# A change to a kernel

A Trainium2 kernel in raw Bass. Each change is traced through the code before it is run; then its result is given, and at the end why.

## The inputs

The reference program's inputs, by name, type and shape:

~~~text
x: float32 [500, 256]
src: int32 [16500]
dst: int32 [16500]
edge_attr_128: float32 [16500, 128]
edge_attr_64: float32 [16500, 64]
edge_weight: float32 [16500]
L0_gnn_w1: float32 [256, 64]
L0_gnn_b1: float32 [64]
L0_gnn_kw1: float32 [128, 32]
L0_gnn_kb1: float32 [32]
L0_gnn_kw2: float32 [32, 4160]
L0_gnn_kb2: float32 [4160]
L0_gnn_w2: float32 [64, 256]
L0_gnn_b2: float32 [256]
L0_gnn_g_in: float32 [256]
L0_gnn_be_in: float32 [256]
L0_gnn_m_in: float32 [256]
L0_gnn_v_in: float32 [256]
L0_gnn_g_msg: float32 [64]
L0_gnn_be_msg: float32 [64]
L0_gnn_m_msg: float32 [64]
L0_gnn_v_msg: float32 [64]
L0_gnn_g_upd: float32 [64]
L0_gnn_be_upd: float32 [64]
L0_gnn_m_upd: float32 [64]
L0_gnn_v_upd: float32 [64]
L0_gnn_g_out: float32 [256]
L0_gnn_be_out: float32 [256]
L0_gnn_m_out: float32 [256]
L0_gnn_v_out: float32 [256]
L1_gnn_Wq: float32 [256, 256]
L1_gnn_bq: float32 [256]
L1_gnn_Wk: float32 [256, 256]
L1_gnn_bk: float32 [256]
L1_gnn_Wv: float32 [256, 256]
L1_gnn_bv: float32 [256]
L1_gnn_We: float32 [64, 256]
L1_gnn_be: float32 [256]
L1_gnn_bias: float32 [256]
~~~

## The kernel

This version passes the check below. Parts that the changes do not touch are left out, as marked.

~~~python
import concourse.bass as bass
from concourse import mybir
from contextlib import ExitStack
N, E = 500, 16500
D, DE0, DE1 = 256, 128, 64
H0, KH = 64, 32
HEADS, C = 8, 32
EPS = 1e-5
P = 128
NB, NP = 4, 125
A = 2
STEPS = -(-E // (P * A * 2))
GR = 2 * STEPS
# ... lines 14 to 19 stand in the diff
KI = KH + 1
BUF0 = 3
STEPS0 = GR // BUF0
SEGS = 2
SEG = STEPS0 // SEGS
IPS = KI // SEG
XW = KI * WIN
CS = CH * WIN
ROUNDS = -(-N // WIN)
SC = CS // SEGS
PC = 99
NPC = CS // PC
VECS0 = ["g_in", "be_in", "m_in", "v_in", "g_out", "be_out", "m_out", "v_out", "b2"]
VECS1 = ["bq", "bk", "bv", "be", "bias"]
assert N == NB * NP and SC <= 512 and CS % PC == 0 and SEG * SEGS == STEPS0 and BUF0 * STEPS0 == GR and IPS * SEG == KI and A * (XW + WIN) <= 512
F = mybir.dt.float32
FR = mybir.dt.float32r
I32 = mybir.dt.int32
ALU = mybir.AluOpType
ACT = mybir.ActivationFunctionType
AX = mybir.AxisListType.X
class Chain:
    def __init__(self, eng, sem):
        self.eng, self.sem, self.n = eng, sem, 0
# ... lines 44 to 52 left out
def ds(start, size):
    return bass.ds(start, size)
def normalised(nc, eng, ch, sqrt_in, sqrt_done, tiles, xin, hout, n, ready=None):
    mean, var, rs, tmp, sq = tiles
    ch.link(nc.vector.tensor_reduce(mean[:, :], xin[:, :, :], AX, ALU.add))
    ch.link(nc.vector.tensor_scalar(mean[:, :], mean[:, :], 1.0 / D, None, ALU.mult))
    ch.link(nc.vector.tensor_tensor(hout[:, :, :], xin[:, :, :], mean[:, :].unsqueeze(2).to_broadcast([NP, NB, D]), ALU.subtract))
    ch.link(nc.vector.tensor_tensor(sq[:, :, :], hout[:, :, :], hout[:, :, :], ALU.mult))
    ch.link(nc.vector.tensor_reduce(var[:, :], sq[:, :, :], AX, ALU.add))
    nc.vector.tensor_scalar(var[:, :], var[:, :], 1.0 / D, EPS, ALU.mult, ALU.add).then_inc(sqrt_in, 1)
    eng.wait_ge(sqrt_done, n)
    rsqrt_refined(nc, ch, rs[:, :], var[:, :], tmp[:, :])
    ch.link(nc.vector.tensor_tensor(hout[:, :, :], hout[:, :, :], rs[:, :].unsqueeze(2).to_broadcast([NP, NB, D]), ALU.mult))
    last = nc.vector.tensor_scalar(hout[:, :, :], hout[:, :, :], 0.0, None, ALU.max)
    if ready is None:
        ch.link(last)
    else:
        last.then_inc(ready, 1)
def rsqrt_refined(nc, ch, rs, v, tmp):
    ch.wait()
    ch.link(nc.vector.reciprocal(rs, rs))
    ch.link(nc.vector.tensor_tensor(tmp, rs, rs, ALU.mult))
    ch.link(nc.vector.tensor_tensor(tmp, tmp, v, ALU.mult))
    ch.link(nc.vector.tensor_scalar(tmp, tmp, -0.5, 1.5, ALU.mult, ALU.add))
    ch.link(nc.vector.tensor_tensor(rs, rs, tmp, ALU.mult))
def build(nc, a, out):
    mtab = nc.dram_tensor("mtab", [N, 2 * H0], F, kind="Internal").ap()
    qtab = nc.dram_tensor("qtab", [N, D], F, kind="Internal").ap()
    ktab = nc.dram_tensor("ktab", [N + WIN1, 2 * D], F, kind="Internal").ap()
    vtab = nc.dram_tensor("vtab", [N + WIN1, 2 * D], F, kind="Internal").ap()
    eh_d = nc.dram_tensor("eh_d", [P, GR, GE], F, kind="Internal").ap()
    src_d = nc.dram_tensor("src_d", [EP], F, kind="Internal").ap()
    dst_d = nc.dram_tensor("dst_d", [EP], F, kind="Internal").ap()
    lo_i_d = nc.dram_tensor("lo_i_d", [CH], I32, kind="Internal").ap()
    lo_d = nc.dram_tensor("lo_d", [CH], F, kind="Internal").ap()
    span_d = nc.dram_tensor("span_d", [CH], F, kind="Internal").ap()
    node_d = nc.dram_tensor("node_d", [CS], F, kind="Internal").ap()
    ctx = ExitStack()
    with ctx:
        def sb(name, shape, dt=F, c=ctx):
            return c.enter_context(nc.sbuf_tensor(name, shape, dt))
# ... lines 94 to 96 left out
        psum = ctx.enter_context(nc.psum_tensor("psum", [P, 8, 512], F))
        s.psum = psum
        s.ps = [psum[:, i, :] for i in range(8)]
        s.ident = sb("ident", [P, P])
        s.xres = sb("xres", [NP, NB, D])
        s.src_i = sb("src_i", [P, CH], I32)
        s.src_f = sb("src_f", [P, CH])
# ... lines 104 to 110 left out
        s.wn = sb("wn", [P, STEPS])
        s.wn0 = sb("wn0", [P, STEPS])
        s.iota_n = sb("iota_n", [P, N])
        s.iota_w = sb("iota_w", [P, WIN])
        s.nodeid = sb("nodeid", [NP, NB])
# ... lines 116 to 124 left out
        s.QT = sb("QT", [NP, NB, 2, D], FR)
        stage_nodes1(nc, a, s, qtab, ktab, vtab)
        s.alpha = sb("alpha", [P, CH, HEADS])
        s.dstb = sb("dstb", [P, STEPS, P])
# ... lines 129 to 132 left out
def stage_nodes0(nc, a, s, mtab, lo_d, lo_i_d, span_d, node_d, src_d, dst_d, ktab, vtab):
    with ExitStack() as ctx:
        def sb(name, shape, dt=F):
            return ctx.enter_context(nc.sbuf_tensor(name, shape, dt))
        def sem(name):
            return ctx.enter_context(nc.semaphore(name))
# ... lines 139 to 177 left out
        zero = sb("zero_rows", [WIN1, 2 * D])
# ... lines 179 to 202 left out
        def _(sp):
# ... lines 204 to 213 left out
            sp.dma_start(ktab[N:, :], zero[:, :]).then_inc(rows_out, 16)
            sp.dma_start(vtab[N:, :], zero[:, :]).then_inc(rows_out, 16)
            sp.wait_ge(rows_out, 64)
            sp.wait_ge(m_ready, 1)
            sp.dma_start(mtab.rearrange("(b p) d -> p b d", p=NP), Mt[:, :, :].bitcast(F)).then_inc(m_out, 16)
            sp.wait_ge(m_out, 16)
        @block.scalar
        def _(act):
            act.dma_start(dr[:, :, :], a["dst_rows"]).then_inc(dst_in, 16)
            act.dma_start(sr[:, :, :], a["src_rows"]).then_inc(dst_in, 16)
            act.dma_start(s.src_i[:, :], a["src_pc"]).then_inc(edge_in, 16)
# ... lines 225 to 333 left out
        def _(pe):
# ... lines 335 to 338 left out
            for k in range(2):
                for b in range(NB):
                    last = nc.tensor.transpose(s.ps[k][:, b * NP:(b + 1) * NP], s.h[:, b, k * P:(k + 1) * P], s.ident[0:NP, 0:NP])
# ... lines 342 to 344 left out
            for b in range(NB):
                for k in range(2):
                    last = nc.tensor.matmul(s.ps[2][0:NP, b * H0:(b + 1) * H0], s.hT[:, k, b, :], w1[:, k, :],
                                            start=(k == 0), stop=(k == 1))
            last.then_inc(mm_done, 1)
def stage_edges0(nc, a, s, mtab, eh_d):
    with ExitStack() as ctx:
        def sb(name, shape, dt=F):
            return ctx.enter_context(nc.sbuf_tensor(name, shape, dt))
        def sem(name):
            return ctx.enter_context(nc.semaphore(name))
        def each(f, name, *args):
            return [f(f"{name}{u}", *args) for u in range(BUF0)]
        ea = each(sb, "ea", [P, 2, GE])
        hi = each(sb, "ehi", [P, GE])
        eh = each(sb, "eh", [P, GE], FR)
        idx = each(sb, "idx", [P, A], I32)
# ... lines 362 to 366 left out
        X = each(sb, "X", [P, A, 2, KI, WIN], FR)
        Ts = sb("Ts", [P, IPS, H0])
        BT = sb("BT", [P, KI, CS])
        CT = sb("CT", [KI, CS])
        UT = sb("UT", [H0, CS])
        U = sb("U", [PC, NPC, H0])
# ... lines 373 to 376 left out
        idx_ready = sem("idx_ready")
# ... lines 378 to 399 left out
        FREE = BUF0
# ... lines 401 to 441 left out
        def _(pe):
# ... lines 443 to 451 left out
            def turned(r, t, u):
# ... lines 453 to 456 left out
                for c in range(A):
                    last = nc.tensor.transpose(s.ps[3 + u][:, GE + c * KH:GE + (c + 1) * KH], hidT[u][:, c * P:(c + 1) * P], s.ident[0:KH, 0:KH])
# ... lines 459 to 470 left out
            def edges_T(r, n, i, seg, first, last_i):
                for j in range(IPS):
                    last = nc.tensor.matmul(s.ps[6][0:H0, 0:SC], Ts[:, j, :], BT[:, ds(i * IPS + j, 1), ds(seg * SC, SC)].rearrange("p i c -> p (i c)"),
                                            start=(first and j == 0), stop=False)
                last.then_inc(ts_used, 1)
            def step(r, t):
                for u in range(BUF0):
                    turned(r, t + (u + 1) // BUF0, (u + 1) % BUF0)
                    hidden(r, t + (u + 2) // BUF0, (u + 2) % BUF0)
                    sums(r, t, u)
# ... lines 481 to 485 left out
            with pe.Fori(0, rounds(pe)) as r:
# ... lines 487 to 514 left out
                for j in range(NPC):
                    last = nc.tensor.transpose(s.ps[7][0:PC, j * H0:(j + 1) * H0], UT[:, j:CS:NPC], s.ident[0:H0, 0:H0])
# ... lines 517 to 519 left out
                for j in range(NPC):
                    last = nc.tensor.matmul(s.ps[6][0:H0, 0:N], U[:, j, :], sel[:, j, :], start=(j == 0), stop=(j == NPC - 1))
                last.then_inc(upd_done, 1)
                pe.wait_ge(round_done, r + 1)
        @block.scalar
        def _(act):
            act.sem_inc(hidT_kept, FREE)
            act.sem_inc(bt_kept, FREE)
            act.sem_inc(ut_kept, 1)
            def indices(r, t, u):
                for c in range(A):
                    act.wait_ge(mg_in[u][c], (r * STEPS0 + t) * 16)
                nc.scalar.copy(idx[u][:, :], s.src_i[:, ds((t * BUF0 + u) * A, A)]).then_inc(idx_ready, 1)
            def prepare(r, t, u):
                g = t * BUF0 + u
                act.wait_ge(hidT_done, r * GR + g + (FREE + 1))
                act.wait_ge(hid_done, r * GR + g + 1)
                nc.scalar.activation(hidT[u][:, :], s.ps[3 + u][0:KH, 0:GE], ACT.Relu, bias=s.kb1[:, :]).then_inc(hidT_kept, 1)
                act.wait_ge(eh_out[u], (r * STEPS0 + t) * 16)
                act.wait_ge(eh_ready, r * GR + g + 1)
                nc.scalar.activation(eh[u][0:DE1, :], ea[u][0:DE1, 1, :], ACT.Copy)
                nc.scalar.activation(hi[u][DE1:P, :].bitcast(FR), ea[u][DE1:P, 1, :], ACT.Copy).then_inc(hi_ready, 1)
            def keep(r, t, u):
                g = t * BUF0 + u
                act.wait_ge(bt_done, (r * GR + g) * A + (FREE * A + A))
# ... lines 545 to 547 left out
                nc.scalar.activation(CT[:, ds(at, A * WIN)].rearrange("p (c w) -> p c w", c=A),
                                     s.ps[u][0:KI, 0:A * YW].rearrange("p (c y) -> p c y", c=A)[:, :, XW:YW], ACT.Copy).then_inc(bt_kept, 1)
            def load_T(r, v, i):
                act.wait_ge(ts_used, (r * SEGS + v) * SEG + i + 1)
                nc.scalar.copy(Ts[:, :, :], s.T[:, ds(i * IPS, IPS), :]).then_inc(ts_ready, 1)
            def keep_UT(r, v):
                act.wait_ge(ut_done, r * SEGS + v + 1)
                nc.scalar.activation(UT[:, ds(v * SC, SC)], s.ps[6][0:H0, 0:SC], ACT.Copy).then_inc(ut_kept, 1)
            def step(r, t):
                for u in range(BUF0):
                    indices(r, t + 1, u)
                    keep(r, t, u)
                    prepare(r, t + 1, u)
            with act.Fori(0, rounds(act)) as r:
# ... lines 562 to 578 left out
                nc.scalar.activation(U[:, :, :].rearrange("p a j -> p (a j)"), s.ps[7][0:PC, 0:NPC * H0], ACT.Copy).then_inc(u_kept, 1)
                act.wait_ge(round_done, r + 1)
                act.sem_inc(waited_act, 1)
        @block.vector
        def _(ve):
            ve.sem_inc(eh_ready, FREE)
            ve.sem_inc(wh_ready, FREE)
            with ve.Fori(0, rounds(ve)) as r:
                with ve.Fori(0, STEPS0) as t:
                    for u in range(BUF0):
# ... lines 589 to 594 left out
                        ve.wait_ge(hid_done, n + (FREE + 1))
                        nc.vector.tensor_tensor(wh[u][:, :, 0:KH], s.ps[3 + u][:, GE:GE + A * KH].rearrange("p (a i) -> p a i", a=A),
                                                s.w[:, ds(g * A, A)].unsqueeze(2).to_broadcast([P, A, KH]), ALU.mult).then_inc(wh_ready, 1)
                        ve.wait_ge(wh_ready, n + (FREE + 1))
                        nc.vector.tensor_copy(wp[u][:, 0, :, :].bitcast(FR), wh[u][:, :, :]).then_inc(wp_ready, 1)
                        ve.wait_ge(hi_ready, n + 1)
                        nc.vector.tensor_tensor(eh[u][DE1:P, :], ea[u][DE1:P, 1, :], hi[u][DE1:P, :], ALU.subtract).then_inc(eh_ready, 1)
                        ve.wait_ge(wp_ready, n * 2 + 1)
                        nc.vector.tensor_tensor(wp[u][:, 1, :, :].bitcast(FR), wh[u][:, :, :], wp[u][:, 0, :, :], ALU.subtract).then_inc(wp_ready, 1)
                        ve.wait_ge(wp_ready, n * 2 + 2)
                        for c in range(A):
                            nc.vector.tensor_tensor(X[u][:, c, :, :, :], wp[u][:, :, c, :].unsqueeze(3).to_broadcast([P, 2, KI, WIN]),
                                                    mask[u][:, c, :].unsqueeze(1).unsqueeze(1).to_broadcast([P, 2, KI, WIN]),
                                                    ALU.mult).then_inc(x_ready, 1)
                for j in range(NPC):
                    last = nc.vector.tensor_scalar(sel[:, j, :], s.iota_n[0:PC, :], s.node[:, j:j + 1], None, ALU.is_equal)
                last.then_inc(sel_ready, 1)
# ... lines 612 to 615 left out
                nc.vector.tensor_tensor(s.updT[:, :], s.ps[6][0:H0, 0:N], s.updT[:, :], ALU.add).then_inc(round_done, 1)
                ve.wait_ge(round_done, r + 1)
def stage_nodes1(nc, a, s, qtab, ktab, vtab):
    with ExitStack() as ctx:
        def sb(name, shape, dt=F):
            return ctx.enter_context(nc.sbuf_tensor(name, shape, dt))
        def sem(name):
            return ctx.enter_context(nc.semaphore(name))
# ... lines 624 to 631 left out
        W = sb("Wqkv", [P, 2, 3, D])
# ... lines 633 to 655 left out
        def _(sp):
# ... lines 657 to 661 left out
            for i, tab in enumerate((ktab, vtab)):
                sp.wait_ge(kv_ready, i + 1)
                sp.dma_start(tab[0:N, :].rearrange("(b p) d -> p b d", p=NP), kv[:, i, :, :, :].rearrange("p b h d -> p b (h d)")).then_inc(kv_out, 16)
            sp.wait_ge(kv_out, 48)
        @block.scalar
        def _(act):
# ... lines 668 to 671 left out
            for k in range(2):
                act.activation(s.hT[:, k, :, :].rearrange("p b n -> p (b n)"), s.ps[2 + k][:, 0:N], ACT.Copy).then_inc(hT_ready, 1)
            for i in range(2):
                act.wait_ge(sum_ready, i + 1)
                act.activation(kv[:, i, :, 0, :].bitcast(FR), kvf[:, i, :, :], ACT.Copy).then_inc(hi_ready, 1)
        @block.tensor
        def _(pe):
            pe.wait_ge(upd_ready, 1)
            for b in range(NB):
                last = nc.tensor.matmul(s.ps[b // 2][0:NP, (b % 2) * D:(b % 2 + 1) * D], updR[:, b * NP:(b + 1) * NP], s.w2s[:, :],
                                        start=True, stop=True)
            last.then_inc(out0_done, 1)
            pe.wait_ge(h_ready, 1)
            for k in range(2):
                for b in range(NB):
                    last = nc.tensor.transpose(s.ps[2 + k][:, b * NP:(b + 1) * NP], s.h[:, b, k * P:(k + 1) * P], s.ident[0:NP, 0:NP])
                last.then_inc(hT_done, 1)
            pe.wait_ge(hT_ready, 2)
            pe.wait_ge(w_in, 48)
            for i in range(3):
                for b in range(NB):
                    bank = s.ps[(4, 6, 0)[i] + b // 2]
                    for k in range(2):
                        last = nc.tensor.matmul(bank[0:NP, (b % 2) * D:(b % 2 + 1) * D], s.hT[:, k, b, :], W[:, k, i, :],
                                                start=(k == 0), stop=(k == 1))
                last.then_inc(qkv_done, 1)
        @block.vector
        def _(ve):
# ... lines 700 to 702 left out
            ch.link(nc.vector.tensor_tensor(kb[:, :], nv["bk"], nv["be"], ALU.add))
            ve.wait_ge(out0_done, 1)
            for b in range(2):
                ch(nc.vector.tensor_tensor(s.xres[:, 2 * b:2 * b + 2, :], s.ps[b][0:NP, :].rearrange("p (b d) -> p b d", b=2),
                                           s.xres[:, 2 * b:2 * b + 2, :], ALU.add))
            ch.wait()
            normalised(nc, ve, ch, sqrt_in, sqrt_done, (s.mean, s.var, s.rs, s.tmp4, s.sq), s.xres, s.h, 1, h_ready)
            ch.link(nc.vector.tensor_tensor(s.xres[:, :, :], s.xres[:, :, :], nv["bias"].unsqueeze(1).to_broadcast([NP, NB, D]), ALU.add))
            for i, (bias, to, ready) in enumerate(((nv["bq"], qf[:, :, :], q_ready), (kb[:, :], kvf[:, 0, :, :], sum_ready),
                                                   (nv["bv"], kvf[:, 1, :, :], sum_ready))):
                ve.wait_ge(qkv_done, i + 1)
                last = nc.vector.tensor_tensor(to.rearrange("p (a b) d -> p a b d", a=2), s.psum[0:NP, (4, 6, 0)[i]:(6, 8, 2)[i], :].rearrange("p a (b d) -> p a b d", b=2),
                                               bias.unsqueeze(1).unsqueeze(1).to_broadcast([NP, 2, 2, D]), ALU.add).then_inc(ready, 1)
                if i == 0:
                    ve.wait_ge(q_ready, 1)
                    ch.link(nc.vector.tensor_copy(s.QT[:, :, 0, :], qf[:, :, :]))
                    ch(nc.vector.tensor_tensor(s.QT[:, :, 1, :], qf[:, :, :], s.QT[:, :, 0, :].bitcast(F), ALU.subtract))
            for i in range(2):
                ve.wait_ge(hi_ready, i + 1)
                nc.vector.tensor_tensor(kv[:, i, :, 1, :].bitcast(FR), kvf[:, i, :, :], kv[:, i, :, 0, :], ALU.subtract).then_inc(kv_ready, 1)
def stage_scores(nc, a, s, qtab, ktab, eh_d, src_d, dst_d):
    with ExitStack() as ctx:
        def sb(name, shape, dt=F):
# ... lines 726 to 749 stand in the diff
        q_done = sem("q_done")
        q_kept = sem("q_kept")
        key_done = sem("key_done")
        pr_ready = sem("pr_ready")
        alpha_done = sem("alpha_done")
        wp_ready = sem("wp_ready")
        wh_ready = sem("we_hi_ready")
# ... lines 757 to 764 stand in the diff
        def _(sp):
            sp.dma_start(We[0:DE1, :], a["We"]).then_inc(we_in, 16)
            sp.dma_start(We[DE1:P, :], a["We"]).then_inc(we_in, 16)
            chunks = dst_d.rearrange("(t c e) -> c t e", c=2 * A, e=P)
            for c in range(2 * A):
# ... lines 770 to 848 stand in the diff
            ve.wait_ge(wh_ready, 1)
# ... lines 850 to 891 stand in the diff
                nc.vector.tensor_tensor(s.alpha[:, :, :], s.alpha[:, :, :], part_sum[:, :, :], ALU.add).then_inc(round_done, 1)
                ve.wait_ge(round_done, r + 1)
def stage_softmax(nc, a, s):
    with ExitStack() as ctx:
        def sb(name, shape, dt=F):
            return ctx.enter_context(nc.sbuf_tensor(name, shape, dt))
        def sem(name):
            return ctx.enter_context(nc.semaphore(name))
        pm = sb("pm", [P, HEADS])
        am = sb("am", [P, HEADS])
        sm = sb("sm", [P, HEADS])
        masked = sem("masked")
        pm_ready = sem("pm_ready")
# ... lines 905 to 912 left out
        first = E // P
        @block.gpsimd
        def _(pl):
            part = s.alpha[:, first:, :]
            nc.gpsimd.affine_select(out=part, in_=part, compare_op=ALU.is_ge, fill=-3.0e38, base=E - 1 - first * P,
                                    pattern=[[-P, CH - first], [0, HEADS]], channel_multiplier=-1).then_inc(masked, 1)
            pl.wait_ge(pm_ready, 1)
            nc.gpsimd.partition_all_reduce(am[:, :], pm[:, :], P, bass.bass_isa.ReduceOp.max).then_inc(am_ready, 1)
            pl.wait_ge(sm_ready, 1)
            nc.gpsimd.partition_all_reduce(pm[:, :], sm[:, :], P, bass.bass_isa.ReduceOp.add).then_inc(total_ready, 1)
        @block.vector
        def _(ve):
            nc.vector.tensor_copy(s.wn[:, :], s.wn0[:, :])
            nc.vector.tensor_copy(s.start[:, :], s.lo_i[:, :])
            ve.wait_ge(masked, 1)
            nc.vector.tensor_reduce(pm[:, :], by_head, AX, ALU.max).then_inc(pm_ready, 1)
            ve.wait_ge(am_ready, 1)
            nc.vector.tensor_tensor(s.alpha[:, :, :], s.alpha[:, :, :], am[:, :].unsqueeze(1).to_broadcast([P, CH, HEADS]),
                                    ALU.subtract).then_inc(shifted, 1)
            ve.wait_ge(exp_done, 1)
            nc.vector.tensor_reduce(sm[:, :], by_head, AX, ALU.add).then_inc(sm_ready, 1)
            ve.wait_ge(total_ready, 1)
            nc.vector.reciprocal(s.rsum[:, :], pm[:, :]).then_inc(rsum_ready, 1)
        @block.scalar
        def _(act):
            act.wait_ge(shifted, 1)
            act.activation(s.alpha[:, :, :], s.alpha[:, :, :], ACT.Exp, scale=float(C) ** -0.5).then_inc(exp_done, 1)
def stage_values(nc, a, s, vtab, out):
    with ExitStack() as ctx:
        def sb(name, shape, dt=F):
# ... lines 943 to 961 stand in the diff
        ph_ready = sem("ph_ready")
        pl_ready = sem("pl_ready")
        oh_ready = sem("oh2_ready")
        sum_done = sem("sum_done")
        all_done = sem("all_done")
        outT_kept = sem("outT_kept")
        turned = sem("turned")
        zero_ready = sem("zero_ready")
        scaled_ready = sem("scaled_ready")
        res_ready = sem("res_ready")
# ... lines 972 to 992 stand in the diff
            sp.wait_ge(res_out, 16)
        @block.gpsimd
# ... lines 995 to 1059 stand in the diff
                for h in range(2):
                    last = nc.tensor.transpose(s.ps[b][0:NP, h * HALF:(h + 1) * HALF], outT[:, h, b * NP:(b + 1) * NP], s.ident[:, :])
            last.then_inc(turned, 1)
        @block.vector
        def _(ve):
# ... lines 1065 to 1097 stand in the diff
            ve.wait_ge(turned, 1)
            nc.vector.tensor_tensor(scaled[:, :, :].rearrange("p b (h c) -> p b h c", c=C),
                                    s.psum[0:NP, 0:NB, 0:D].rearrange("p b (h c) -> p b h c", c=C),
                                    s.rsum[0:NP, :].unsqueeze(1).unsqueeze(3).to_broadcast([NP, NB, HEADS, C]), ALU.mult).then_inc(scaled_ready, 1)
            ve.wait_ge(scaled_ready, 1)
            nc.vector.tensor_tensor(res[:, :, :], scaled[:, :, :], s.xres[:, :, :], ALU.add).then_inc(res_ready, 1)
def kernel(**inputs):
    import numpy as np
    import concourse.bacc as bacc
    from concourse.bass_utils import run_bass_kernel_spmd
    x = {k: np.ascontiguousarray(v) for k, v in inputs.items()}
    l0 = {k[7:]: v for k, v in x.items() if k.startswith("L0_gnn_")}
    l1 = {k[7:]: v for k, v in x.items() if k.startswith("L1_gnn_")}
# ... lines 1111 to 1114 left out
    src, dst = padded(x["src"], 0), padded(x["dst"], N - 1)
    kw2 = l0["kw2"].reshape(KH, H0 + 1, H0)
    kb2 = l0["kb2"].reshape(1, H0 + 1, H0)
    rows = np.concatenate([kw2, kb2])
    ea128 = padded(x["edge_attr_128"].T, 0).reshape(P, GR, GE)
    ea64 = padded(x["edge_attr_64"].T, 0).reshape(DE1, GR, GE)
    arrays = {
# ... lines 1122 to 1133 left out
        "T": np.ascontiguousarray(rows[:, 1:, :].transpose(2, 0, 1)),
        "T0": np.ascontiguousarray(rows[:, 0, :]),
# ... lines 1136 to 1139 left out
    out = nc.dram_tensor("out", [N, D], F, kind="ExternalOutput").ap()
# ... lines 1141 to 1143 left out
~~~

## The check

Each version is built for the chip and then run in the instruction-level simulator with its race detector on. The run must end, and the outputs must be finite and agree with the reference within bounds. A version can fail by a data race, a semaphore race, a deadlock, NaN or inf, wrong values, a read of memory that it has not written, or a refusal by the build. The simulator fills memory that was never written with NaN and refuses most reads of bytes that still belong to an earlier tile.

## Change 1, to the kernel above

~~~diff
--- before.py
+++ after.py
@@ -14,6 +14,10 @@
 CH = GR * A
 EP = CH * P
 GE = A * P
+BUF1 = 6
+STEPS1 = GR // BUF1
+PAIRS = BUF1 // 2
+BANKS = 3
 WIN = 6
 WIN1 = 16
 R1 = 2 * WIN1
@@ -726,24 +730,24 @@
             return ctx.enter_context(nc.sbuf_tensor(name, shape, dt))
         def sem(name):
             return ctx.enter_context(nc.semaphore(name))
-        def two(f, name, *args):
-            return [f(f"{name}{u}", *args) for u in range(2)]
+        def each(f, name, n, *args):
+            return [f(f"{name}{u}", *args) for u in range(n)]
         We = sb("We", [P, D])
         Wp = sb("Wp", [P, 2, D], FR)
-        eh = two(sb, "eh1", [P, GE], FR)
-        kw = sb("kw", [P, D], FR)
-        mt = sb("mt", [P, P], FR)
+        eh = each(sb, "eh1", BUF1, [P, GE], FR)
+        kw = each(sb, "kwin", PAIRS, [P, D], FR)
+        mt = each(sb, "mt", PAIRS, [P, P], FR)
         srcb = sb("srcb", [NP, STEPS, P])
-        ohT = sb("ohT", [NP, NB, P], FR)
-        idx = two(sb, "idx1", [P, A], I32)
-        qg = two(sb, "qg", [P, A, D])
-        pr = two(sb, "pr", [P, A, D])
+        ohT = each(sb, "ohT", 2, [NP, NB, P], FR)
+        idx = each(sb, "idx1", BUF1, [P, A], I32)
+        qg = each(sb, "qg", BUF1, [P, A, D])
+        pr = each(sb, "pr", 2, [P, A, D])
         part_sum = sb("part_sum", [P, CH, HEADS])
         we_in = sem("we_in")
         rows_in = sem("rows_in")
-        eh_in = two(sem, "eh1_in")
-        kw_in = [[sem(f"kw_in{u}{c}") for c in range(A)] for u in range(2)]
-        qg_in = [[sem(f"qg_in{u}{c}") for c in range(A)] for u in range(2)]
+        eh_in = each(sem, "eh1_in", BUF1)
+        kw_in = [[sem(f"kw_in{u}{c}") for c in range(A)] for u in range(BUF1)]
+        qg_in = [[sem(f"qg_in{u}{c}") for c in range(A)] for u in range(BUF1)]
         idx_ready = sem("idx1_ready")
         mt_ready = sem("mt_ready")
         oh_ready = sem("oh_ready")
@@ -757,8 +761,10 @@
         round_done = sem("round1_done")
         waited = sem("waited1")
         block = ctx.enter_context(nc.Block())
-        FREE = 2
-        PE_Q = (1, A - 1)
+        FREE = BUF1
+        PE_Q = A - 1
+        def past(n, depth):
+            return n + (FREE + 1 - depth)
         def rounds(eng):
             return eng.value_load(s.rounds1[0:1, 0:1], min_val=0, max_val=N // WIN1) + 1
         @block.sync
@@ -770,79 +776,91 @@
                 sp.dma_start(s.dstb[c * R1:(c + 1) * R1, :, :], chunks[c:c + 1, :, :].to_broadcast([R1, STEPS, P])).then_inc(rows_in, 16)
             sp.dma_start(srcb[:, :, :], src_d.rearrange("(t c e) -> c t e", c=2 * A, e=P)[2 * A - 1:2 * A, :, :].to_broadcast([NP, STEPS, P])).then_inc(rows_in, 16)
             with sp.Fori(0, rounds(sp)) as r:
-                with sp.Fori(0, STEPS) as t:
-                    for u in range(2):
-                        g = t * 2 + u
-                        sp.wait_ge(key_done, r * GR + g + 1)
+                with sp.Fori(0, STEPS1) as t:
+                    for u in range(BUF1):
+                        g = t * BUF1 + u
+                        sp.wait_ge(key_done, past(r * GR + g, BUF1))
                         sp.dma_start(eh[u][:, :].bitcast(F), eh_d[:, ds(g, 1), :].rearrange("p g e -> p (g e)")).then_inc(eh_in[u], 16)
                         for c in range(A):
                             first = sp.value_load(s.start[0:1, ds(g * A + c, 1)], min_val=0, max_val=N)
-                            row = (u * A + c) * R1
-                            sp.dma_start(kw[row:row + R1, :].bitcast(F), ktab.rearrange("n (h d) -> (n h) d", h=2)[ds(first * 2, R1), :]).then_inc(kw_in[u][c], 16)
+                            row = (u % 2 * A + c) * R1
+                            sp.dma_start(kw[u // 2][row:row + R1, :].bitcast(F), ktab.rearrange("n (h d) -> (n h) d", h=2)[ds(first * 2, R1), :])\
+                              .then_inc(kw_in[u][c], 16)
                 sp.wait_ge(round_done, r + 1)
         @block.gpsimd
         def _(pl):
             with pl.Fori(0, rounds(pl)) as r:
-                with pl.Fori(0, STEPS) as t:
-                    for u in range(2):
-                        g = t * 2 + u
-                        pl.wait_ge(pr_ready, r * GR + g + 1)
+                with pl.Fori(0, STEPS1) as t:
+                    for u in range(BUF1):
+                        g = t * BUF1 + u
+                        pl.wait_ge(pr_ready, past(r * GR + g, BUF1))
                         pl.wait_ge(idx_ready, r * GR + g + 1)
                         pl.sem_inc(waited, 1)
                         for c in range(A):
-                            if (u, c) != PE_Q:
+                            if (u % 2, c) != (1, PE_Q):
                                 pl.indirect_dma_start(qg[u][:, c, :], None, qtab, bass.IndirectOffsetOnAxis(idx[u][:, c:c + 1], 0))\
                                   .then_inc(qg_in[u][c], 16)
         @block.scalar
         def _(act):
-            def prepare(r, t, u):
-                g = t * 2 + u
-                act.wait_ge(pr_ready, r * GR + g + 1)
-                nc.scalar.copy(idx[u][:, :], s.src_i[:, ds(g * A, A)]).then_inc(idx_ready, 1)
+            AHEAD = BUF1 - 2
+            def indices(r, t, u):
+                act.wait_ge(pr_ready, past(r * GR + t * BUF1 + u, BUF1))
+                nc.scalar.copy(idx[u][:, :], s.src_i[:, ds((t * BUF1 + u) * A, A)]).then_inc(idx_ready, 1)
+            def keep_queries(r, t, u):
+                g = t * BUF1 + u
+                act.wait_ge(q_done, (r * STEPS + t * PAIRS) + (u // 2 + 3))
+                act.wait_ge(pr_ready, past(r * GR + g, BUF1))
+                nc.scalar.activation(qg[u][:, PE_Q, :], s.ps[6 + u // 2 % 2][:, 0:D], ACT.Copy).then_inc(q_kept, 1)
+            def step(r, t, last=False):
+                for u in range(BUF1):
+                    if not last or u + AHEAD < BUF1:
+                        indices(r, t + (u + AHEAD) // BUF1, (u + AHEAD) % BUF1)
+                    if u % 2:
+                        keep_queries(r, t, u)
+            act.sem_inc(q_kept, 2)
             with act.Fori(0, rounds(act)) as r:
-                prepare(r, 0, 0)
-                prepare(r, 0, 1)
-                with act.Fori(0, STEPS - 1) as t:
-                    prepare(r, t + 1, 0)
-                    act.wait_ge(q_done, r * STEPS + t + 1)
-                    nc.scalar.activation(qg[1][:, A - 1, :], s.ps[4][:, 0:D], ACT.Copy).then_inc(q_kept, 1)
-                    prepare(r, t + 1, 1)
-                act.wait_ge(q_done, r * STEPS + STEPS)
-                act.wait_ge(pr_ready, r * GR + GR)
-                nc.scalar.activation(qg[1][:, A - 1, :], s.ps[4][:, 0:D], ACT.Copy).then_inc(q_kept, 1)
+                for u in range(AHEAD):
+                    indices(r, 0, u)
+                with act.Fori(0, STEPS1 - 1) as t:
+                    step(r, t)
+                step(r, STEPS1 - 1, True)
         @block.tensor
         def _(pe):
             pe.sem_inc(key_done, FREE)
+            pe.sem_inc(q_done, 2)
             pe.wait_ge(wp_ready, 1)
-            def queries(r, t):
-                pe.wait_ge(oh_ready, r * STEPS + t + 1)
-                pe.wait_ge(q_kept, r * STEPS + t)
+            def queries(r, t, v):
+                n = r * STEPS + t * PAIRS + v
+                pe.wait_ge(oh_ready, n + 1)
+                pe.wait_ge(q_kept, n + 1)
                 for b in range(NB):
                     for part in range(2):
-                        last = nc.tensor.matmul(s.ps[4][:, 0:D], ohT[:, b, :], s.QT[:, b, part, :],
+                        last = nc.tensor.matmul(s.ps[6 + v % 2][:, 0:D], ohT[v % 2][:, b, :], s.QT[:, b, part, :],
                                                 start=(b == 0 and part == 0), stop=(b == NB - 1 and part == 1))
                 last.then_inc(q_done, 1)
             def keys(r, t, u):
-                g = t * 2 + u
-                pe.wait_ge(eh_in[u], (r * STEPS + t) * 16 + 16)
-                pe.wait_ge(mt_ready, r * GR + g + 1)
-                pe.wait_ge(pr_ready, r * GR + g + 1)
+                n = r * GR + t * BUF1 + u
+                pe.wait_ge(eh_in[u], (r * STEPS1 + t) * 16 + 16)
+                pe.wait_ge(mt_ready, n + 1)
+                pe.wait_ge(pr_ready, past(n, BANKS))
                 for c in range(A):
                     for part in range(2):
-                        nc.tensor.matmul(s.ps[u * A + c][:, 0:D], eh[u][:, c * P:(c + 1) * P], Wp[:, part, :], start=(part == 0), stop=False)
+                        nc.tensor.matmul(s.ps[u % BANKS * A + c][:, 0:D], eh[u][:, c * P:(c + 1) * P], Wp[:, part, :], start=(part == 0), stop=False)
                 for c in range(A):
-                    row = (u * A + c) * R1
-                    pe.wait_ge(kw_in[u][c], (r * STEPS + t) * 16 + 16)
-                    last = nc.tensor.matmul(s.ps[u * A + c][:, 0:D], mt[row:row + R1, :], kw[row:row + R1, :], start=False, stop=True)
+                    row = (u % 2 * A + c) * R1
+                    pe.wait_ge(kw_in[u][c], (r * STEPS1 + t) * 16 + 16)
+                    last = nc.tensor.matmul(s.ps[u % BANKS * A + c][:, 0:D], mt[u // 2][row:row + R1, :], kw[u // 2][row:row + R1, :], start=False, stop=True)
                 last.then_inc(key_done, 1)
             with pe.Fori(0, rounds(pe)) as r:
-                with pe.Fori(0, STEPS) as t:
-                    keys(r, t, 0)
-                    queries(r, t)
-                    keys(r, t, 1)
+                with pe.Fori(0, STEPS1) as t:
+                    for v in range(PAIRS):
+                        queries(r, t, v)
+                        keys(r, t, 2 * v)
+                        keys(r, t, 2 * v + 1)
         @block.vector
         def _(ve):
             ve.sem_inc(pr_ready, FREE)
+            ve.sem_inc(alpha_done, 2)
             ve.wait_ge(we_in, 32)
             nc.vector.tensor_copy(Wp[:, 0, :], We[:, :]).then_inc(wh_ready, 1)
             nc.vector.memset(s.alpha[:, :, :], 0.0)
@@ -850,42 +868,51 @@
             nc.vector.tensor_tensor(Wp[:, 1, :], We[:, :], Wp[:, 0, :].bitcast(F), ALU.subtract).then_inc(wp_ready, 1)
             ve.wait_ge(rows_in, 16 * (2 * A + 1))
             def masks(r, t, u):
-                g = t * 2 + u
-                rows = slice(u * A * R1, (u + 1) * A * R1)
-                ve.wait_ge(key_done, r * GR + g + 1)
-                nc.vector.tensor_scalar(mt[rows, :], s.dstb[rows, ds(t, 1), :].rearrange("p t e -> p (t e)"), s.wn[rows, ds(t, 1)], None,
-                                        ALU.is_equal).then_inc(mt_ready, 1)
-            def one_hot(r, t):
-                ve.wait_ge(q_done, r * STEPS + t)
+                n = r * GR + t * BUF1 + u
+                rows = slice(u % 2 * A * R1, (u % 2 + 1) * A * R1)
+                ve.wait_ge(key_done, past(n, BUF1))
+                nc.vector.tensor_scalar(mt[u // 2][rows, :], s.dstb[rows, ds(t * PAIRS + u // 2, 1), :].rearrange("p t e -> p (t e)"),
+                                        s.wn[rows, ds(t * PAIRS + u // 2, 1)], None, ALU.is_equal).then_inc(mt_ready, 1)
+            def one_hot(r, t, v):
+                ve.wait_ge(q_done, r * STEPS + t * PAIRS + v + 1)
                 for b in range(NB):
-                    last = nc.vector.tensor_scalar(ohT[:, b, :], srcb[:, ds(t, 1), :].rearrange("p t e -> p (t e)"), s.nodeid[:, b:b + 1], None, ALU.is_equal)
+                    last = nc.vector.tensor_scalar(ohT[v % 2][:, b, :], srcb[:, ds(t * PAIRS + v, 1), :].rearrange("p t e -> p (t e)"),
+                                                   s.nodeid[:, b:b + 1], None, ALU.is_equal)
                 last.then_inc(oh_ready, 1)
             def scores(r, t, u):
-                g = t * 2 + u
+                g = t * BUF1 + u
                 for c in range(A):
-                    if (u, c) != PE_Q:
-                        ve.wait_ge(qg_in[u][c], (r * STEPS + t) * 16 + 16)
-                if u:
-                    ve.wait_ge(q_kept, r * STEPS + t + 1)
-                ve.wait_ge(key_done, r * GR + g + (FREE + 1))
-                nc.vector.tensor_tensor(pr[u][:, :, :], s.psum[:, u * A:(u + 1) * A, 0:D], qg[u][:, :, :], ALU.mult).then_inc(pr_ready, 1)
-                ve.wait_ge(pr_ready, r * GR + g + (FREE + 1))
+                    if (u % 2, c) != (1, PE_Q):
+                        ve.wait_ge(qg_in[u][c], (r * STEPS1 + t) * 16 + 16)
+                    else:
+                        ve.wait_ge(q_kept, (r * STEPS + t * PAIRS) + (u // 2 + 3))
+                ve.wait_ge(key_done, past(r * GR + g, 0))
+                ve.wait_ge(alpha_done, r * GR + g + 1)
+                nc.vector.tensor_tensor(pr[u % 2][:, :, :], s.psum[:, u % BANKS * A:(u % BANKS + 1) * A, 0:D], qg[u][:, :, :], ALU.mult).then_inc(pr_ready, 1)
+            def add(r, t, u):
+                g = t * BUF1 + u
+                ve.wait_ge(pr_ready, past(r * GR + g, 0))
                 nc.vector.tensor_reduce(part_sum[:, ds(g * A, A), :].rearrange("p a h -> p (a h)"),
-                                        pr[u][:, :, :].rearrange("p a (h c) -> p (a h) c", c=C), AX, ALU.add).then_inc(alpha_done, 1)
+                                        pr[u % 2][:, :, :].rearrange("p a (h c) -> p (a h) c", c=C), AX, ALU.add).then_inc(alpha_done, 1)
+            def ahead(r, t, v):
+                masks(r, t, 2 * v)
+                masks(r, t, 2 * v + 1)
+                one_hot(r, t, v)
+            def pair(r, t, v, more=True):
+                scores(r, t, 2 * v)
+                if more:
+                    ahead(r, t + (v + 1) // PAIRS, (v + 1) % PAIRS)
+                add(r, t, 2 * v)
+                scores(r, t, 2 * v + 1)
+                add(r, t, 2 * v + 1)
             with ve.Fori(0, rounds(ve)) as r:
-                masks(r, 0, 0)
-                one_hot(r, 0)
-                masks(r, 0, 1)
-                with ve.Fori(0, STEPS - 1) as t:
-                    ve.wait_ge(alpha_done, r * GR + t * 2)
-                    scores(r, t, 0)
-                    masks(r, t + 1, 0)
-                    one_hot(r, t + 1)
-                    scores(r, t, 1)
-                    masks(r, t + 1, 1)
-                scores(r, STEPS - 1, 0)
-                scores(r, STEPS - 1, 1)
-                ve.wait_ge(alpha_done, r * GR + GR)
+                ahead(r, 0, 0)
+                with ve.Fori(0, STEPS1 - 1) as t:
+                    for v in range(PAIRS):
+                        pair(r, t, v)
+                for v in range(PAIRS):
+                    pair(r, STEPS1 - 1, v, v < PAIRS - 1)
+                ve.wait_ge(alpha_done, r * GR + GR + 2)
                 nc.vector.memset(Wp[:, :, :].bitcast(F), 0.0)
                 nc.vector.tensor_scalar(s.wn[:, :], s.wn[:, :], float(WIN1), None, ALU.add)
                 nc.vector.tensor_scalar(s.start[:, :], s.start[:, :], float(WIN1), float(N), ALU.add, ALU.min)
@@ -943,19 +970,19 @@
             return ctx.enter_context(nc.sbuf_tensor(name, shape, dt))
         def sem(name):
             return ctx.enter_context(nc.semaphore(name))
-        def two(f, name, *args):
-            return [f(f"{name}{u}", *args) for u in range(2)]
-        vw = sb("vw", [P, D], FR)
-        mt = sb("mt2", [P, P], FR)
-        pv = two(sb, "pv", [P, A, D])
-        ph = two(sb, "ph", [P, A, D], FR)
-        pl_ = two(sb, "pl", [P, A, D], FR)
-        oh = two(sb, "oh", [P, A, N], FR)
+        def each(f, name, n, *args):
+            return [f(f"{name}{u}", *args) for u in range(n)]
+        vw = each(sb, "vwin", PAIRS, [P, D], FR)
+        mt = each(sb, "mtv", PAIRS, [P, P], FR)
+        pv = each(sb, "pv_", BANKS, [P, A, D])
+        ph = each(sb, "ph_", BANKS, [P, A, D], FR)
+        pl_ = each(sb, "pl_", BANKS, [P, A, D], FR)
+        oh = each(sb, "oh_", BANKS, [P, A, N], FR)
         zero = sb("zero", [P, N])
         outT = sb("outT", [P, 2, N])
         scaled = sb("scaled", [NP, NB, D])
         res = sb("res", [NP, NB, D])
-        vw_in = [[sem(f"vw_in{u}{c}") for c in range(A)] for u in range(2)]
+        vw_in = [[sem(f"vw_in{u}{c}") for c in range(A)] for u in range(BUF1)]
         mt_ready = sem("mt2_ready")
         vg_done = sem("vg_done")
         pv_ready = sem("pv_ready")
@@ -972,21 +999,24 @@
         res_out = sem("res_out")
         round_done = sem("round2_done")
         block = ctx.enter_context(nc.Block())
-        FREE = 2
+        FREE = BUF1
         HALF = D // 2
+        def past(n, depth):
+            return n + (FREE + 1 - depth)
         def rounds(eng):
             return eng.value_load(s.rounds1[0:1, 0:1], min_val=0, max_val=N // WIN1) + 1
         @block.sync
         def _(sp):
             with sp.Fori(0, rounds(sp)) as r:
-                with sp.Fori(0, STEPS) as t:
-                    for u in range(2):
-                        g = t * 2 + u
-                        sp.wait_ge(vg_done, r * GR + g + 1)
+                with sp.Fori(0, STEPS1) as t:
+                    for u in range(BUF1):
+                        g = t * BUF1 + u
+                        sp.wait_ge(vg_done, past(r * GR + g, BUF1))
                         for c in range(A):
                             first = sp.value_load(s.start[0:1, ds(g * A + c, 1)], min_val=0, max_val=N)
-                            row = (u * A + c) * R1
-                            sp.dma_start(vw[row:row + R1, :].bitcast(F), vtab.rearrange("n (h d) -> (n h) d", h=2)[ds(first * 2, R1), :]).then_inc(vw_in[u][c], 16)
+                            row = (u % 2 * A + c) * R1
+                            sp.dma_start(vw[u // 2][row:row + R1, :].bitcast(F), vtab.rearrange("n (h d) -> (n h) d", h=2)[ds(first * 2, R1), :])\
+                              .then_inc(vw_in[u][c], 16)
                 sp.wait_ge(round_done, r + 1)
             sp.wait_ge(res_ready, 1)
             sp.dma_start(out.rearrange("(b p) d -> p b d", p=NP), res[:, :, :]).then_inc(res_out, 16)
@@ -995,65 +1025,67 @@
         def _(pl):
             pl.sem_inc(pl_ready, FREE)
             with pl.Fori(0, rounds(pl)) as r:
-                with pl.Fori(0, STEPS) as t:
-                    for u in range(2):
-                        g = t * 2 + u
-                        pl.wait_ge(ph_ready, r * GR + g + (FREE + 1))
-                        pl.wait_ge(sum_done, r * GR + g + 1)
-                        nc.gpsimd.tensor_tensor(pl_[u][:, :, :], pv[u][:, :, :], ph[u][:, :, :].bitcast(F), ALU.subtract).then_inc(pl_ready, 1)
+                with pl.Fori(0, STEPS1) as t:
+                    for u in range(BUF1):
+                        n = r * GR + t * BUF1 + u
+                        b = u % BANKS
+                        pl.wait_ge(ph_ready, past(n, 0))
+                        pl.wait_ge(sum_done, past(n, BANKS))
+                        nc.gpsimd.tensor_tensor(pl_[b][:, :, :], pv[b][:, :, :], ph[b][:, :, :].bitcast(F), ALU.subtract).then_inc(pl_ready, 1)
         @block.scalar
         def _(act):
             act.sem_inc(ph_ready, FREE)
             with act.Fori(0, rounds(act)) as r:
-                with act.Fori(0, STEPS) as t:
-                    for u in range(2):
-                        g = t * 2 + u
-                        act.wait_ge(pv_ready, r * GR + g + (FREE + 1))
-                        act.wait_ge(sum_done, r * GR + g + 1)
-                        act.wait_ge(pl_ready, r * GR + g + 1)
-                        nc.scalar.activation(ph[u][:, :, :], pv[u][:, :, :], ACT.Copy).then_inc(ph_ready, 1)
+                with act.Fori(0, STEPS1) as t:
+                    for u in range(BUF1):
+                        n = r * GR + t * BUF1 + u
+                        b = u % BANKS
+                        act.wait_ge(pv_ready, past(n, 0))
+                        act.wait_ge(sum_done, past(n, BANKS))
+                        act.wait_ge(pl_ready, past(n, BANKS))
+                        nc.scalar.activation(ph[b][:, :, :], pv[b][:, :, :], ACT.Copy).then_inc(ph_ready, 1)
             act.wait_ge(all_done, 1)
             for h in range(2):
-                act.activation(outT[:, h, :], s.ps[4 + h][:, 0:N], ACT.Copy).then_inc(outT_kept, 1)
+                act.activation(outT[:, h, :], s.ps[6 + h][:, 0:N], ACT.Copy).then_inc(outT_kept, 1)
         @block.tensor
         def _(pe):
             pe.sem_inc(vg_done, FREE)
             pe.sem_inc(sum_done, FREE)
             pe.wait_ge(zero_ready, 1)
             for h in range(2):
-                nc.tensor.matmul(s.ps[4 + h][:, 0:N], zero[:, 0:P], zero[:, :], start=True, stop=False)
+                nc.tensor.matmul(s.ps[6 + h][:, 0:N], zero[:, 0:P], zero[:, :], start=True, stop=False)
             def values(r, t, u):
-                g = t * 2 + u
-                pe.wait_ge(mt_ready, r * GR + g + 1)
-                pe.wait_ge(pv_ready, r * GR + g + 1)
+                n = r * GR + t * BUF1 + u
+                pe.wait_ge(mt_ready, n + 1)
+                pe.wait_ge(pv_ready, past(n, BANKS))
                 for c in range(A):
-                    row = (u * A + c) * R1
-                    pe.wait_ge(vw_in[u][c], (r * STEPS + t) * 16 + 16)
-                    last = nc.tensor.matmul(s.ps[u * A + c][:, 0:D], mt[row:row + R1, :], vw[row:row + R1, :], start=True, stop=True)
+                    row = (u % 2 * A + c) * R1
+                    pe.wait_ge(vw_in[u][c], (r * STEPS1 + t) * 16 + 16)
+                    last = nc.tensor.matmul(s.ps[u % BANKS * A + c][:, 0:D], mt[u // 2][row:row + R1, :], vw[u // 2][row:row + R1, :], start=True, stop=True)
                 last.then_inc(vg_done, 1)
             def add(r, t, u):
-                g = t * 2 + u
-                pe.wait_ge(oh_ready, r * GR + g + 1)
-                pe.wait_ge(ph_ready, r * GR + g + (FREE + 1))
-                pe.wait_ge(pl_ready, r * GR + g + (FREE + 1))
-                for part in (ph, pl_):
+                n = r * GR + t * BUF1 + u
+                pe.wait_ge(oh_ready, n + 1)
+                for part, ready in ((ph, ph_ready), (pl_, pl_ready)):
+                    pe.wait_ge(ready, past(n, 0))
                     for c in range(A):
                         for h in range(2):
-                            last = nc.tensor.matmul(s.ps[4 + h][:, 0:N], part[u][:, c, h * HALF:(h + 1) * HALF], oh[u][:, c, :],
+                            last = nc.tensor.matmul(s.ps[6 + h][:, 0:N], part[u % BANKS][:, c, h * HALF:(h + 1) * HALF], oh[u % BANKS][:, c, :],
                                                     start=False, stop=False)
                 last.then_inc(sum_done, 1)
+            def step(r, t, last=False):
+                for u in range(BUF1):
+                    if not last or u + 2 < BUF1:
+                        values(r, t + (u + 2) // BUF1, (u + 2) % BUF1)
+                    add(r, t, u)
             with pe.Fori(0, rounds(pe)) as r:
                 values(r, 0, 0)
                 values(r, 0, 1)
-                with pe.Fori(0, STEPS - 1) as t:
-                    add(r, t, 0)
-                    values(r, t + 1, 0)
-                    add(r, t, 1)
-                    values(r, t + 1, 1)
-                add(r, STEPS - 1, 0)
-                add(r, STEPS - 1, 1)
+                with pe.Fori(0, STEPS1 - 1) as t:
+                    step(r, t)
+                step(r, STEPS1 - 1, True)
             for h in range(2):
-                last = nc.tensor.matmul(s.ps[4 + h][:, 0:N], zero[:, 0:P], zero[:, :], start=False, stop=True)
+                last = nc.tensor.matmul(s.ps[6 + h][:, 0:N], zero[:, 0:P], zero[:, :], start=False, stop=True)
             last.then_inc(all_done, 1)
             pe.wait_ge(outT_kept, 2)
             for b in range(NB):
@@ -1065,33 +1097,37 @@
             ve.sem_inc(pv_ready, FREE)
             nc.vector.memset(zero[:, :], 0.0).then_inc(zero_ready, 1)
             def masks(r, t, u):
-                g = t * 2 + u
-                rows = slice(u * A * R1, (u + 1) * A * R1)
-                ve.wait_ge(vg_done, r * GR + g + 1)
-                nc.vector.tensor_scalar(mt[rows, :], s.dstb[rows, ds(t, 1), :].rearrange("p t e -> p (t e)"), s.wn[rows, ds(t, 1)], None,
-                                        ALU.is_equal).then_inc(mt_ready, 1)
+                rows = slice(u % 2 * A * R1, (u % 2 + 1) * A * R1)
+                ve.wait_ge(vg_done, past(r * GR + t * BUF1 + u, BUF1))
+                nc.vector.tensor_scalar(mt[u // 2][rows, :], s.dstb[rows, ds(t * PAIRS + u // 2, 1), :].rearrange("p t e -> p (t e)"),
+                                        s.wn[rows, ds(t * PAIRS + u // 2, 1)], None, ALU.is_equal).then_inc(mt_ready, 1)
             def weigh(r, t, u):
-                g = t * 2 + u
-                ve.wait_ge(vg_done, r * GR + g + (FREE + 1))
-                ve.wait_ge(pl_ready, r * GR + g + 1)
-                nc.vector.tensor_tensor(pv[u][:, :, :].rearrange("p a (h c) -> p a h c", c=C),
-                                        s.psum[:, u * A:(u + 1) * A, 0:D].rearrange("p a (h c) -> p a h c", c=C),
+                g = t * BUF1 + u
+                b = u % BANKS
+                ve.wait_ge(vg_done, past(r * GR + g, 0))
+                ve.wait_ge(pl_ready, past(r * GR + g, BANKS))
+                nc.vector.tensor_tensor(pv[b][:, :, :].rearrange("p a (h c) -> p a h c", c=C),
+                                        s.psum[:, b * A:(b + 1) * A, 0:D].rearrange("p a (h c) -> p a h c", c=C),
                                         s.alpha[:, ds(g * A, A), :].unsqueeze(3).to_broadcast([P, A, HEADS, C]),
                                         ALU.mult).then_inc(pv_ready, 1)
-                ve.wait_ge(sum_done, r * GR + g + 1)
+            def one_hot(r, t, u):
+                g = t * BUF1 + u
+                ve.wait_ge(sum_done, past(r * GR + g, BANKS))
                 for c in range(A):
-                    last = nc.vector.tensor_scalar(oh[u][:, c, :], s.iota_n[:, :], s.src_f[:, ds(g * A + c, 1)], None, ALU.is_equal)
+                    last = nc.vector.tensor_scalar(oh[u % BANKS][:, c, :], s.iota_n[:, :], s.src_f[:, ds(g * A + c, 1)], None, ALU.is_equal)
                 last.then_inc(oh_ready, 1)
+            def step(r, t, last=False):
+                for u in range(BUF1):
+                    weigh(r, t, u)
+                    if not last or u + 3 < BUF1:
+                        masks(r, t + (u + 3) // BUF1, (u + 3) % BUF1)
+                    one_hot(r, t, u)
             with ve.Fori(0, rounds(ve)) as r:
-                masks(r, 0, 0)
-                masks(r, 0, 1)
-                with ve.Fori(0, STEPS - 1) as t:
-                    weigh(r, t, 0)
-                    masks(r, t + 1, 0)
-                    weigh(r, t, 1)
-                    masks(r, t + 1, 1)
-                weigh(r, STEPS - 1, 0)
-                weigh(r, STEPS - 1, 1)
+                for u in range(3):
+                    masks(r, 0, u)
+                with ve.Fori(0, STEPS1 - 1) as t:
+                    step(r, t)
+                step(r, STEPS1 - 1, True)
                 nc.vector.tensor_scalar(s.wn[:, :], s.wn[:, :], float(WIN1), None, ALU.add)
                 nc.vector.tensor_scalar(s.start[:, :], s.start[:, :], float(WIN1), float(N), ALU.add, ALU.min).then_inc(round_done, 1)
                 ve.wait_ge(round_done, r + 1)
~~~

### Trace

1. Constants: STEPS = 33, GR = 66, CH = 132, BUF1 = 6, STEPS1 = 11, PAIRS = 3, BANKS = 3, R1 = 32. Hunks in order:
- Constants: BUF1, STEPS1, PAIRS, BANKS are added.
- Scores buffers: `eh`, `idx`, `qg` become 6; `kw`, `mt` 3; `ohT` 2; `pr` 2. There are 30 DMA semaphores instead of 10.
- Scores helpers: FREE = 6, `past(n, depth)` = n + 7 - depth.
- Scores engines: keys use banks `u % BANKS * A + c` (0 to 5), queries banks `6 + v % 2`. `q_done`, `q_kept`, `alpha_done` start at 2, `key_done`, `pr_ready` at 6.
- Scores vector code: `ahead`, `pair`, and a separate `add` for the reduction.
- Values buffers: `pv`, `ph`, `pl_`, `oh` 3 each; `vw`, `mt` 3; 12 `vw_in`.
- Values engines: products in banks 0 to 5, accumulators moved to 6 and 7, lookahead of 2 on PE and 3 on VectorE.

2. Is `past` right? `key_done` starts at 6, so `past(n, BUF1)` = n+1 means group n-6 is done, `past(n, BANKS)` = n+4 means group n-3, and `past(n, 0)` = n+7 means group n. For n = 0 to 5 the first is met by the preset. 11 * 6 = 66 = GR, so no group is lost.

3. `eh[u]` and `kw[u // 2]` rows `(u % 2 * A + c) * R1`: the slot of group n is next written by group n+6, after `sp.wait_ge(key_done, past(r * GR + g, BUF1))`. Rows 0, 32, 64, 96 keep u even and odd apart. `mt` has the same wait in `masks`. These reuses are ordered.

4. Key banks: group n and n+3 share a pair of banks, since 3 divides 6 even across trips. `keys` waits `pr_ready` at `past(n, BANKS)`, so the product that read group n-3 has completed. `pr[u % 2]` repeats every 2 groups, 2 divides 6, and `ve.wait_ge(alpha_done, r * GR + g + 1)` with a preset of 2 means group n-2 is reduced.

5. Query banks: does `v % 2` alternate over the running pair number p = 3t + v? For p = 0, 1, 2, 3, 4, 5 the v is 0, 1, 2, 0, 1, 2, so the banks are 6, 7, 6, 6, 7, 6. Pairs 2 and 3 are adjacent and share bank 6 and `ohT[0]`, because PAIRS is odd.

6. Is `ohT[0]` overwritten too early? `one_hot(r, 1, 0)` waits `q_done >= 4`, which is only pair 1 with the preset of 2. But it is issued inside `pair(r, 0, 2)` after `scores(r, 0, 4)`, which waits `key_done` for group 4. PE issues `queries(r, t, 2)` before `keys(r, t, 4)`, and the Trainium skill states that matmuls start and complete in program order. Hence pair 2's reads of `ohT[0]` are over: that buffer is covered.

7. Is bank 6 covered likewise? Pair 2's reader is ScalarE: `keep_queries(r, 0, 5)` waits `q_done >= 0 + (2 + 3)` = 5, then reads `s.ps[6 + 5 // 2 % 2]` = `s.ps[6]`. Pair 3's writer is `queries(r, 1, 0)` with n = 3: `pe.wait_ge(oh_ready, 4)` and `pe.wait_ge(q_kept, 4)`. `q_kept` starts at 2, so 4 means two copies, pairs 0 and 1. Pair 2's copy is the increment to 5. Its first matmul has `start=True` and overwrites bank 6.

8. Does another chain force pair 2's copy ahead of it?
- `oh_ready` 4 follows `scores(r, 0, 4)`. That waits `qg_in[4][0..1]`, `key_done` of group 4 and `alpha_done`. Group 4 is even, so it never waits `q_kept`.
- `qg_in[4]` follows `idx_ready` 5, from `indices` of group 4, issued by ScalarE at u = 0, long before the copy at u = 5.
- `scores(r, 0, 3)` waits `q_kept >= 4`: pair 1 again. `scores(r, 0, 5)`, the one waiting `q_kept >= 5`, comes after `ahead(r, 1, 0)` in `pair`.
- PE's preceding `keys(r, 0, 5)` waits `pr_ready` 9, group 2, and `mt_ready` 6, made in an earlier `ahead`.
- `eh_in[5]` and `kw_in[5]` follow only `key_done` presets.
So no wait on PE's path includes the copy of pair 2. Conversely ScalarE's copy waits `q_done` 5, which also remains true after pair 3 has written.

9. Timing: ScalarE before the copy runs `indices(r, 1, 3)`, n = 9, waiting `pr_ready` 10, group 3. The copy may therefore start about when group 3 is scored, and PE's pair 3 only after group 4 is scored and the one-hot written. The copy would often come first, but only by speed. The Trainium skill requires semaphore-guarding PSUM by bank and quadrant; a TensorE write against a ScalarE read there is a collision, here over the same columns 0 to 255. The same pattern recurs at every trip boundary, ten times in each round. At a round boundary `alpha_done` at GR + 2 covers all copies, so that one is ordered.

10. Scores deadlock check: ScalarE's `indices` for groups 4 and 5 pass on the preset (waits 5 and 6). Group 6 waits `pr_ready` 7, group 0, which needs no copy. Group 7 waits for group 1, whose copy was issued at u = 1. Group 9 waits for group 3, whose copy was issued at u = 3, group 11 for group 5, copied at u = 5. PE's `queries` for pair 1 needs `one_hot` after `scores` of group 0, whose keys are issued earlier. No cycle shows.

11. Values: `pv`, `ph`, `pl_`, `oh` repeat every 3 groups; `weigh` waits `pl_ready` for group n-3, ScalarE waits `sum_done` and `pl_ready` for n-3, GpSimd `sum_done` for n-3, `one_hot` the same. PE's `values` waits `pv_ready` for n-3. VectorE's masks run 3 ahead and PE's values 2 ahead, so `weigh` of 2 finds values 2 issued before add 0; values 3 needs weigh 0 only. Accumulators in 6 and 7 are disjoint from 0 to 5. The final transposes to banks 0 to 3 follow `outT_kept`, hence every earlier `weigh`.

12. Space: scores buffers grow by about 17 KiB per partition, while the much larger `BT` (about 102 KiB) belongs to an earlier scope. New names such as `kwin0`, `mtv0`, `oh_0` differ from each other. New operands are of the same kinds as before.

13. Weighing: the values stage and the key path look ordered, and nothing is met earlier. Bank 6 between pair 2's ScalarE copy and pair 3's matmul has no ordering wait at the first trip boundary of the first round, and a detector that follows orderings should report it whatever the timing. Wrong values are the lesser possibility, since the copy usually wins. The forecast is a data race on PSUM.

Verdict before the run: it fails with a data race (chance of passing: 7 in 100).

### Result

The version failed with a data race.

~~~text
PsumBankConflict: PSUM bank conflict (core 0): PE WRITE(psum) and the earlier Activation READ(psum) both use PSUM bank 6, partitions 0-31, and nothing orders them: the earlier instruction is Activation instruction #528 and engine PE is only synchronized with Activation instructions through #525.
Prior Instruction I-2604 : ACT Activation wait:S[pr_ready]>=R[Activation_tmp_2601] out=[dt.float32@qg5_set+256:[[512, 128], [1, 256]]] in=[dt.float32@psum_set+3072:[[4096, 128], [1, 256]], 0, 1, 0] func=ActivationFunctionType.Copy  update:S[q_kept]++1
Current Instruction I-2674 :  PE Matmult wait:S[q_kept]>=R[PE_tmp_2670] out=[dt.float32@psum_set+3072:[[4096, 128], [1, 256]]] in=[dt.float32r@QT_set:[[2048, 125], [1, 256]], dt.float32r@ohT0_set:[[512, 125], [1, 128]]] start_tensor_calc=True stop_tensor_calc=False tile_size=(128, 128) tile_position=(0, 0) 
~~~

## Trying a fix

Steps 5, 7 and 8 found this. I-2604, Activation #528, is a query copy out of bank 6; I-2674 is PE's `start=True` matmul of a `v` = 0 pair into it. The wait `q_kept >= n + 1` stops one copy short, as with engine PE synchronized only through #525.

~~~diff
--- before.py
+++ after.py
@@ -833,5 +833,5 @@
                 n = r * STEPS + t * PAIRS + v
                 pe.wait_ge(oh_ready, n + 1)
-                pe.wait_ge(q_kept, n + 1)
+                pe.wait_ge(q_kept, n + (2 if v == 0 else 1))
                 for b in range(NB):
                     for part in range(2):
@@ -875,5 +875,5 @@
                                         s.wn[rows, ds(t * PAIRS + u // 2, 1)], None, ALU.is_equal).then_inc(mt_ready, 1)
             def one_hot(r, t, v):
-                ve.wait_ge(q_done, r * STEPS + t * PAIRS + v + 1)
+                ve.wait_ge(q_done, r * STEPS + t * PAIRS + v + (2 if v == 0 else 1))
                 for b in range(NB):
                     last = nc.vector.tensor_scalar(ohT[v % 2][:, b, :], srcb[:, ds(t * PAIRS + v, 1), :].rearrange("p t e -> p (t e)"),
~~~

With the preset of 2, `n + 2` means pair n-1 is copied, and the `q_done` wait now covers `ohT[0]` directly. Pair 0 passes on the presets. The new risk is a deadlock, but pair 2's copy needs only its own queries and group 3's product, whose keys PE issued earlier. Later rounds count alike. Space is unchanged. A fault hidden in the values stage is the main remaining doubt. Chance of passing: 88 in 100.

The patched version passed the check.

The run confirms that the two longer waits pass; the patched version was not run on a chip. The `q_kept` wait cures the fault by ordering. It gives up the overlap of each later trip's first queries with the preceding copy. The `q_done` hunk was not tested alone and adds no order beyond step 6. The forecast's "needs only its own queries and group 3's product" omits that this product also awaits `q_kept`, `qg_in` and `alpha_done`.

## Why change 1 failed

The rule is that a wait two uses deep frees a bank only if the bank's last use lies at least two uses back. An odd `PAIRS` breaks this where `v` restarts. Before the change, the one bank `s.ps[4]` was protected by `pe.wait_ge(q_kept, r * STEPS + t)`, which awaits every earlier copy.

A chip is exposed too: the Trainium skill's PSUM page says hardware does not arbitrate a TensorE write against a ScalarE read of one bank and quadrant. A chip was not run.

The trace in hindsight. The forecast before the first run was right. Steps 5, 7 and 8 decided it. Step 11 is false in "values 3 needs weigh 0 only": `values` also waits `mt_ready` 4, from `masks` of group 3, and the `vw_in[3]` loads. Nothing rests on that. The result settles the doubt of step 9, that speed alone orders the two. The pass of the patched version, which keeps the printed values stage and key path, found no fault there in the simulator. "The copy usually wins" in step 13 is a guess about timing.

To carry over. When double buffers, PSUM banks or others, are picked by the parity of an index that restarts every loop trip, and the trip holds an odd number of uses, recount the wait that frees the buffer for the first use of each trip, where the buffer just used comes up again.
